# A change to a kernel

A Trainium2 kernel in raw Bass. Each change is traced through the code before it is run; then its result is given, and at the end why.

## The inputs

From the reference program:

~~~python
kernel_name = 'mk_dlrm_tower_d1_rec_r8_52bc2c'
~~~

The reference program's inputs, by name, type and shape:

~~~text
dense_ctx: float32 [2048, 16]
ids: int32 [2048, 32]
tbl_0: float32 [1250, 64]
tbl_1: float32 [1000, 64]
tbl_2: float32 [125000, 64]
tbl_3: float32 [1000, 64]
tbl_4: float32 [125000, 64]
tbl_5: float32 [1250, 64]
tbl_6: float32 [12500, 64]
tbl_7: float32 [125000, 64]
tbl_8: float32 [1000, 64]
tbl_9: float32 [1250, 64]
tbl_10: float32 [1250, 64]
tbl_11: float32 [12500, 64]
tbl_12: float32 [12500, 64]
tbl_13: float32 [1000, 64]
tbl_14: float32 [1250, 64]
tbl_15: float32 [12500, 64]
tbl_16: float32 [12500, 64]
tbl_17: float32 [1000, 64]
tbl_18: float32 [1000, 64]
tbl_19: float32 [12500, 64]
tbl_20: float32 [12500, 64]
tbl_21: float32 [1000, 64]
tbl_22: float32 [12500, 64]
tbl_23: float32 [1000, 64]
tbl_24: float32 [1250, 64]
tbl_25: float32 [1000, 64]
tbl_26: float32 [1250, 64]
tbl_27: float32 [1250, 64]
tbl_28: float32 [1000, 64]
tbl_29: float32 [1250, 64]
tbl_30: float32 [1000, 64]
tbl_31: float32 [1000, 64]
W_top1: float32 [544, 512]
b_top1: float32 [512]
W_top2: float32 [512, 256]
b_top2: float32 [256]
W_top3: float32 [256, 1]
L0_rec_kernels: float32 [496, 64, 64]
~~~

## The kernel

This version passes the check below.

~~~python
from contextlib import ExitStack
import concourse.bass as bass
from concourse import mybir
ALU = mybir.AluOpType
AXIS = mybir.AxisListType
ACT = mybir.ActivationFunctionType
F32 = mybir.dt.float32
F32R = mybir.dt.float32r
I32 = mybir.dt.int32
P = 128
FEATURES = 32
D = 64
BATCH = 2048
DENSE = 16
H1 = 512
H2 = 256
CHUNK = 512
CHUNKS = BATCH // CHUNK
TILES = CHUNK // P
ROWS = FEATURES // 2
UNITS = [(m, a) for r in range(0, ROWS, 2) for m, n in ((r, r), (r + 1, r + 2)) for a in range(n)]
NU = len(UNITS)
NB = NU // 2
LEFT = FEATURES - 1
KGROUPS = 2 * NU
KBLOCK = 4
KBLOCKS = KGROUPS // KBLOCK
KCOLS = KBLOCK * P
KSLOTS = 4
GSLOTS = 4
XSLOTS = 4
TSLOTS = 3
PSLOTS = 4
ZGROUPS = 64
ZBANKS = KGROUPS // ZGROUPS + 1
EXTRA = DENSE + FEATURES
def unit_lefts(u):
    m, a = UNITS[u]
    return (2 * (m - 1), 2 * m) if a == m else (2 * a, 2 * a + 1)
def unit_rights(u):
    m, a = UNITS[u]
    return (m - 1, m) if a == m else (m, m)
def last_unit(m):
    return UNITS.index((m | 1, m | 1))
def block_unit(b):
    return (KBLOCK * (b + 1) - 1) // 2
K_ORDER = (*range(ZBANKS - 2), ZBANKS - 1, ZBANKS - 2)
MLP_STEPS = ("h1 first", "h1 second", "h2", "y")
MLP_AT = {0: "h1 first", 2: "h1 second", 5: "h2", 8: "y"}
EXTRA_AT = NU - 8
STEPS_FIRST, STEPS_LATER = 2, 1
EAGER_FIRST, EAGER_LATER = 5, 6
K_ROUND_LEAD, K_SPLIT_LEAD = 5, 3
def chunk_order(first):
    order = []
    steps = []
    def turn(m):
        while steps and steps[0][1] < (m - 3 if steps[0][0] == "sum z" else 2 * (m - 3)):
            order.append(steps.pop(0))
        order.append(("turn", m))
        steps.extend([("sum z", m)] + [("split", f) for f in (2 * m, 2 * m + 1) if f < LEFT])
        if m < (EAGER_FIRST if first else EAGER_LATER):
            order.extend(steps)
            steps.clear()
    turn(0)
    turn(1)
    for u, (m, a) in enumerate(UNITS):
        if first:
            if m + 1 < ROWS and a == max(0, m - 3):
                turn(m + 1)
        else:
            if u in MLP_AT:
                order.append(("mlp", MLP_AT[u]))
            if u == 0:
                turn(2)
            if m + 2 < ROWS and a == 0:
                turn(m + 2)
        while any(step in steps for step in [("split", f) for f in unit_lefts(u)]):
            order.append(steps.pop(0))
        order.append(("unit", u))
        if u % 2:
            if first:
                for what, lead in (("split k", K_SPLIT_LEAD), ("round k", K_ROUND_LEAD)):
                    if KSLOTS <= (u + lead) // 2 < KBLOCKS:
                        order.append((what, (u + lead) // 2))
            for _ in range(STEPS_FIRST if first else STEPS_LATER):
                if steps:
                    order.append(steps.pop(0))
        if u % 2 == 1 and u >= 3:
            order.append(("sum", (u - 3) // 2))
        if u == EXTRA_AT:
            order += steps + [("extra", 0)]
            steps.clear()
    return order + [("sum", NB - 1)]
def psum_slots(first):
    users = [e for e in chunk_order(first) if e[0] in ("unit", "mlp")]
    return {e: (n % TSLOTS, users[n - TSLOTS] if n >= TSLOTS else None) for n, e in enumerate(users)}
K_BY_POOL = tuple(b for b in range(36, 54))
def wait_k_split(eng, k_split, k_split_by_pool, b):
    by_pool = sum(other <= b for other in K_BY_POOL)
    if b in K_BY_POOL:
        eng.wait_ge(k_split_by_pool, by_pool)
    else:
        eng.wait_ge(k_split, b + 1 - by_pool)
def wait(eng, sem, c, per_chunk, n):
    if isinstance(c, int) and c * per_chunk + n <= 0:
        return
    eng.wait_ge(sem, c * per_chunk + n)
def program(nc, ids, dense, tables, kg, w1, w2, columns, y):
    ctx = ExitStack()
    with ctx:
        def sb(name, shape, dt=F32):
            return ctx.enter_context(nc.sbuf_tensor(name, shape, dt))
        def sem(name):
            return ctx.enter_context(nc.semaphore(name))
        x_hi = sb("x_hi", [P, LEFT, CHUNK], F32R)
        x_lo = sb("x_lo", [P, LEFT, CHUNK], F32R)
        x_pair = sb("x_pair", [P, XSLOTS, CHUNK])
        x_rows = sb("x_rows", [P, GSLOTS, TILES, 2 * D])
        k_ring = sb("k_ring", [P, KSLOTS, KCOLS], F32R)
        product = sb("product", [P, PSLOTS, 2, CHUNK])
        w1_sb = sb("w1_sb", [P, ZBANKS, H1])
        w2_sb = sb("w2_sb", [P, H1 // P, H2])
        columns_sb = sb("columns_sb", [P, H1 // P + 2 * (H2 // P)])
        b1_sb, b2_sb, w3_sb = columns_sb[:, 0:4], columns_sb[:, 4:6], columns_sb[:, 6:8]
        z_sb = sb("z_sb", [P, ZBANKS, CHUNK])
        h1_sb = sb("h1_sb", [P, H1 // P, CHUNK])
        h2_sb = sb("h2_sb", [P, H2 // P, CHUNK])
        ident = sb("ident", [P, P])
        selector = sb("selector", [P, 62])
        ids_sb = sb("ids_sb", [P, FEATURES * TILES], I32)
        extra_sb = sb("extra_sb", [P, TILES, EXTRA])
        k_raw = h1_sb
        y_sb = h1_sb[0:1, 0, :]
        ps_t = ctx.enter_context(nc.psum_tensor("ps_t", [P, 2 * TSLOTS, CHUNK], F32))
        ps_z = ctx.enter_context(nc.psum_tensor("ps_z", [P, CHUNK], F32))
        ps_x = ctx.enter_context(nc.psum_tensor("ps_x", [P, CHUNK], F32))
        k_store = nc.dram_tensor("k_store", (P, KGROUPS * P), F32, kind="Internal").ap()
        weights_in = sem("weights_in")
        ones_set = sem("ones_set")
        consts_set = sem("consts_set")
        selector_set = sem("selector_set")
        ids_in = sem("ids_in")
        dense_in = sem("dense_in")
        gathered = [sem(f"gathered{s}") for s in range(GSLOTS)]
        may_gather = sem("may_gather")
        turned = sem("turned")
        hi_ready = sem("hi_ready")
        lo_ready = sem("lo_ready")
        x_ready = sem("x_ready")
        pair_ready = sem("pair_ready")
        k_raw_in = [sem(f"k_raw_in{s}") for s in range(KSLOTS)]
        k_hi_ready = sem("k_hi_ready")
        k_split = sem("k_split")
        k_split_by_pool = sem("k_split_by_pool")
        k_stored = [sem(f"k_stored{s}") for s in range(KSLOTS)]
        k_loaded = [sem(f"k_loaded{s}") for s in range(KSLOTS)]
        t_ready = sem("t_ready")
        product_ready = sem("product_ready")
        sums_done = sem("sums_done")
        z_summed = sem("z_summed")
        extra_turned = sem("extra_turned")
        extra_copied = sem("extra_copied")
        z_copied = sem("z_copied")
        h1_summed = sem("h1_summed")
        h1_ready = sem("h1_ready")
        h2_summed = sem("h2_summed")
        h2_ready = sem("h2_ready")
        y_summed = sem("y_summed")
        y_ready = sem("y_ready")
        y_stored = sem("y_stored")
        WEIGHTS = 3 * 16
        block = ctx.enter_context(nc.Block())
        @block.sync
        def _(sp):
            for b in range(KBLOCKS + 2):
                if b < KBLOCKS:
                    if b >= KSLOTS:
                        wait_k_split(sp, k_split, k_split_by_pool, b - KSLOTS)
                    for half in range(2):
                        sp.dma_start(k_raw[half * D:half * D + D, b % KSLOTS, :],
                                     kg[:, b * KCOLS:(b + 1) * KCOLS]).then_inc(k_raw_in[b % KSLOTS], 16)
                if b == 1:
                    sp.dma_start(w1_sb[:], w1.rearrange("(k p) n -> p k n", p=P)).then_inc(weights_in, 16)
                    sp.dma_start(w2_sb[:], w2.rearrange("(k p) n -> p k n", p=P)).then_inc(weights_in, 16)
                    sp.dma_start(columns_sb[:], columns).then_inc(weights_in, 16)
                if b >= 2:
                    o = b - 2
                    wait_k_split(sp, k_split, k_split_by_pool, o)
                    sp.dma_start(k_store[:, o * KCOLS:(o + 1) * KCOLS],
                                 k_ring[:, o % KSLOTS, :].bitcast(F32)).then_inc(k_stored[o % KSLOTS], 16)
            for s in range(KSLOTS):
                sp.wait_ge(k_stored[s], 16 * (KBLOCKS // KSLOTS))
            with sp.Fori(1, CHUNKS) as c:
                for b in range(KBLOCKS):
                    if b < KSLOTS:
                        wait(sp, t_ready, c - 1, NU, block_unit(KBLOCKS + b - KSLOTS) + 1)
                    else:
                        wait(sp, t_ready, c, NU, block_unit(b - KSLOTS) + 1)
                    sp.dma_start(k_ring[:, b % KSLOTS, :].bitcast(F32),
                                 k_store[:, b * KCOLS:(b + 1) * KCOLS]).then_inc(k_loaded[b % KSLOTS], 16)
        def chunk_pool(pool, c, first):
            def gather(m):
                if m >= GSLOTS:
                    wait(pool, turned, c, ROWS, m - GSLOTS + 1)
                    wait(pool, z_summed, c, ROWS, m - GSLOTS + 1)
                pool.sem_inc(may_gather, 1)
                for f in (2 * m, 2 * m + 1):
                    for t in range(TILES):
                        n = f * TILES + t
                        at = (f % 2) * D
                        nc.gpsimd.indirect_dma_start(
                            x_rows[:, m % GSLOTS, t, at:at + D], None, tables[f],
                            bass.IndirectOffsetOnAxis(ap=ids_sb[:, n:n + 1], axis=0),
                        ).then_inc(gathered[m % GSLOTS], 16)
            pool.dma_start(ids_sb[:], ids[bass.ds(c * P, P), :]).then_inc(ids_in, 16)
            wait(pool, ids_in, c, 16, 16)
            for m in range(GSLOTS):
                gather(m)
            splits = 0
            for what, n in chunk_order(first):
                if what == "sum z" and n + GSLOTS < ROWS:
                    if splits:
                        pool.wait_ge(k_split_by_pool, splits)
                    gather(n + GSLOTS)
                    m = n + GSLOTS
                elif what == "split k" and n in K_BY_POOL:
                    pool.wait_ge(gathered[m % GSLOTS], 32 * TILES * (m // GSLOTS + 1))
                    pool.wait_ge(k_hi_ready, n + 1)
                    splits += 1
                    nc.gpsimd.tensor_tensor(k_ring[D:P, n % KSLOTS, :], k_raw[D:P, n % KSLOTS, :],
                                            k_ring[D:P, n % KSLOTS, :], ALU.subtract,
                                            ).then_inc(k_split_by_pool, 1)
            if first:
                pool.wait_ge(k_split_by_pool, splits)
            wait(pool, extra_turned, c, 1, 0)
            pool.dma_start(extra_sb[:, :, 0:DENSE],
                           dense[bass.ds(c * P, P), :].rearrange("p (t k) -> p t k", k=DENSE),
                           ).then_inc(dense_in, 16)
            wait(pool, turned, c, ROWS, ROWS)
            wait(pool, z_summed, c, ROWS, ROWS)
        @block.gpsimd
        def _(pool):
            nc.gpsimd.memset(ident[:], 1.0).then_inc(ones_set, 1)
            pool.wait_ge(ones_set, 1)
            nc.gpsimd.affine_select(out=ident[:], in_=ident[:], compare_op=ALU.is_equal, fill=0.0, base=0,
                                    pattern=[[-1, P]], channel_multiplier=1).then_inc(consts_set, 1)
            pool.wait_ge(consts_set, 1)
            chunk_pool(pool, 0, True)
            with pool.Fori(1, CHUNKS) as c:
                chunk_pool(pool, c, False)
        def chunk_tensor(pe, c, first):
            slots = psum_slots(first)
            def turn(m):
                uses = ROWS // GSLOTS
                wait(pe, gathered[m % GSLOTS], c, 32 * TILES * uses, 32 * TILES * (m // GSLOTS + 1))
                wait(pe, pair_ready, c, ROWS, m)
                if m == 0:
                    wait(pe, extra_copied, c, 1, 0)
                for t in range(TILES):
                    ins = pe.transpose(ps_x[:, t * P:(t + 1) * P], x_rows[:, m % GSLOTS, t, :], ident[:])
                ins.then_inc(turned, 1)
            def slot_free(user):
                slot, before = slots[user]
                if before is None:
                    wait(pe, product_ready, c, NU, 0)
                elif before[0] == "unit":
                    wait(pe, product_ready, c, NU, before[1] + 1)
                elif before[1] == "h1 first":
                    wait(pe, h1_ready, c, H1 // P, 2 - H1 // P)
                elif before[1] == "h1 second":
                    wait(pe, h1_ready, c, H1 // P, 0)
                elif before[1] == "h2":
                    wait(pe, h2_ready, c, H2 // P, 0)
                else:
                    wait(pe, y_ready, c, 1, 0)
                return slot
            def stage1(u):
                m, a = UNITS[u]
                slot = slot_free(("unit", u))
                if a == m:
                    wait(pe, x_ready, c, LEFT, 2 * m + 1)
                elif a == m - 1:
                    wait(pe, x_ready, c, LEFT, 2 * m)
                for g, left in enumerate(unit_lefts(u)):
                    b, at = divmod(2 * u + g, KBLOCK)
                    if at == 0:
                        if first:
                            wait_k_split(pe, k_split, k_split_by_pool, b)
                        else:
                            wait(pe, k_loaded[b % KSLOTS], c - 1, 16 * (KBLOCKS // KSLOTS),
                                 16 * (b // KSLOTS + 1))
                    weights = k_ring[:, b % KSLOTS, at * P:(at + 1) * P]
                    bank = ps_t[:, 2 * slot + g, :]
                    pe.matmul(bank, weights, x_hi[:, left, :], start=True, stop=False)
                    ins = pe.matmul(bank, weights, x_lo[:, left, :], start=False, stop=True)
                ins.then_inc(t_ready, 1)
            def stage2(n):
                wait(pe, product_ready, c, NU, 2 * n + 2)
                bank, at = divmod(4 * n, ZGROUPS)
                if at == 0:
                    wait(pe, z_copied, c, ZBANKS - 1, bank)
                pair = at // 4
                for k in range(4):
                    ins = pe.matmul(ps_z[32 * k:32 * k + 32, :], selector[:, 30 - 2 * pair:62 - 2 * pair],
                                    product[:, (2 * n + k // 2) % PSLOTS, k % 2, :],
                                    start=(pair == 0), stop=(pair == ZGROUPS // 4 - 1))
                ins.then_inc(sums_done, 1)
            def turn_extra():
                wait(pe, dense_in, c, 16, 16)
                wait(pe, z_summed, c, ROWS, ROWS)
                wait(pe, pair_ready, c, ROWS, ROWS)
                for t in range(TILES):
                    ins = pe.matmul(ps_x[0:EXTRA, t * P:(t + 1) * P], extra_sb[:, t, :], ident[:],
                                    start=(t == 0), stop=(t == TILES - 1))
                ins.then_inc(extra_turned, 1)
            for what, n in chunk_order(first):
                if what == "turn":
                    turn(n)
                elif what == "unit":
                    stage1(n)
                elif what == "sum":
                    stage2(n)
                elif what == "mlp":
                    mlp_tensor(pe, c - 1, n, slot_free((what, n)))
                elif what == "extra":
                    turn_extra()
        def mlp_tensor(pe, c, step, slot):
            if step in ("h1 first", "h1 second"):
                for bank in range(2):
                    n = bank + 2 * (step == "h1 second")
                    for k in K_ORDER:
                        rows = EXTRA if k == ZBANKS - 1 else P
                        if n == 0 and k < ZBANKS - 1:
                            wait(pe, z_copied, c, ZBANKS - 1, k + 1)
                        elif n == 0:
                            wait(pe, extra_copied, c, 1, 1)
                        ins = pe.matmul(ps_t[:, 2 * slot + bank, :], w1_sb[0:rows, k, n * P:(n + 1) * P],
                                        z_sb[0:rows, k, :], start=(k == K_ORDER[0]), stop=(k == K_ORDER[-1]))
                    ins.then_inc(h1_summed, 1)
            elif step == "h2":
                for n in range(H2 // P):
                    for k in range(H1 // P):
                        if n == 0:
                            wait(pe, h1_ready, c, H1 // P, k + 1)
                        ins = pe.matmul(ps_t[:, 2 * slot + n, :], w2_sb[:, k, n * P:(n + 1) * P],
                                        h1_sb[:, k, :], start=(k == 0), stop=(k == H1 // P - 1))
                    ins.then_inc(h2_summed, 1)
            else:
                for k in range(H2 // P):
                    wait(pe, h2_ready, c, H2 // P, k + 1)
                    ins = pe.matmul(ps_t[0:1, 2 * slot, :], w3_sb[:, k:k + 1], h2_sb[:, k, :],
                                    start=(k == 0), stop=(k == H2 // P - 1))
                ins.then_inc(y_summed, 1)
        @block.tensor
        def _(pe):
            pe.wait_ge(consts_set, 1)
            pe.wait_ge(selector_set, 3)
            chunk_tensor(pe, 0, True)
            pe.wait_ge(weights_in, WEIGHTS)
            with pe.Fori(1, CHUNKS) as c:
                chunk_tensor(pe, c, False)
            pe.wait_ge(product_ready, CHUNKS * NU)
            for slot, step in enumerate(MLP_STEPS):
                if slot >= TSLOTS:
                    pe.wait_ge(h1_ready, CHUNKS * (H1 // P))
                mlp_tensor(pe, CHUNKS - 1, step, slot % TSLOTS)
        def chunk_vector(dve, c, first):
            slots = psum_slots(first)
            def sum_z(m):
                uses = ROWS // GSLOTS
                wait(dve, gathered[m % GSLOTS], c, 32 * TILES * uses, 32 * TILES * (m // GSLOTS + 1))
                if m == 0:
                    wait(dve, extra_turned, c, 1, 0)
                rows = x_rows[:, m % GSLOTS, :, :].rearrange("p t (f d) -> p t f d", d=D)
                at = DENSE + 2 * m
                dve.tensor_reduce(extra_sb[:, :, at:at + 2], rows, AXIS.X, ALU.add).then_inc(z_summed, 1)
            def split_x(f):
                lanes = slice((f % 2) * D, (f % 2) * D + D)
                wait(dve, hi_ready, c, LEFT, f + 1)
                dve.tensor_tensor(x_lo[lanes, f, :], x_pair[lanes, (f // 2) % XSLOTS, :], x_hi[lanes, f, :],
                                  ALU.subtract).then_inc(lo_ready, 1)
            def split_k(b):
                dve.wait_ge(k_hi_ready, b + 1)
                dve.tensor_tensor(k_ring[D:P, b % KSLOTS, :], k_raw[D:P, b % KSLOTS, :],
                                  k_ring[D:P, b % KSLOTS, :], ALU.subtract).then_inc(k_split, 1)
            def multiply(u):
                m, a = UNITS[u]
                wait(dve, t_ready, c, NU, u + 1)
                if a == 0:
                    wait(dve, pair_ready, c, ROWS, m + 1)
                if u >= PSLOTS:
                    wait(dve, sums_done, c, NB, (u - PSLOTS) // 2 + 1)
                elif u == 0 and not first:
                    wait(dve, sums_done, c, NB, 0)
                slot = 2 * slots[("unit", u)][0]
                if a == m:
                    right = x_pair[:, (m - 1) % XSLOTS:(m - 1) % XSLOTS + 2, :]
                else:
                    right = x_pair[:, m % XSLOTS:m % XSLOTS + 1, :].to_broadcast([P, 2, CHUNK])
                ins = dve.tensor_tensor(product[:, u % PSLOTS, :, :], ps_t[:, slot:slot + 2, :], right, ALU.mult)
                ins.then_inc(product_ready, 1)
            if first:
                for b in range(KSLOTS):
                    split_k(b)
            for what, n in chunk_order(first):
                if what == "sum z":
                    sum_z(n)
                elif what == "split":
                    split_x(n)
                elif what == "split k" and n not in K_BY_POOL:
                    split_k(n)
                elif what == "unit":
                    multiply(n)
        @block.vector
        def _(dve):
            dve.memset(selector[:], 0.0).then_inc(selector_set, 1)
            dve.wait_ge(selector_set, 1)
            dve.memset(selector[0:D, 30:31], 1.0).then_inc(selector_set, 1)
            dve.memset(selector[D:P, 31:32], 1.0).then_inc(selector_set, 1)
            chunk_vector(dve, 0, True)
            with dve.Fori(1, CHUNKS) as c:
                chunk_vector(dve, c, False)
        def chunk_scalar(act, c, first):
            slots = psum_slots(first)
            def copy_x(m):
                wait(act, turned, c, ROWS, m + 1)
                if m >= XSLOTS:
                    wait(act, product_ready, c, NU, last_unit(m - XSLOTS) + 1)
                elif m == 0 and not first:
                    wait(act, product_ready, c, NU, 0)
                pair = x_pair[:, m % XSLOTS, :]
                act.copy(pair, ps_x[:]).then_inc(pair_ready, 1)
                wait(act, pair_ready, c, ROWS, m + 1)
                features = range(2 * m, min(2 * m + 2, LEFT))
                for f in features:
                    lanes = slice((f % 2) * D, (f % 2) * D + D)
                    act.copy(x_hi[lanes, f, :], pair[lanes, :]).then_inc(hi_ready, 1)
                for f in features:
                    lanes, far = slice((f % 2) * D, (f % 2) * D + D), slice((1 - f % 2) * D, (1 - f % 2) * D + D)
                    act.copy(x_hi[far, f, :], pair[lanes, :])
            def copy_lo(f):
                lanes, far = slice((f % 2) * D, (f % 2) * D + D), slice((1 - f % 2) * D, (1 - f % 2) * D + D)
                wait(act, lo_ready, c, LEFT, f + 1)
                act.copy(x_lo[far, f, :], x_lo[lanes, f, :]).then_inc(x_ready, 1)
            def round_k(b):
                wait(act, k_raw_in[b % KSLOTS], 0, 0, 32 * (b // KSLOTS + 1))
                if b >= KSLOTS:
                    act.wait_ge(t_ready, block_unit(b - KSLOTS) + 1)
                    act.wait_ge(k_stored[b % KSLOTS], 16 * (b // KSLOTS))
                act.copy(k_ring[:, b % KSLOTS, :], k_raw[:, b % KSLOTS, :]).then_inc(k_hi_ready, 1)
            def copy_z(k):
                wait(act, sums_done, c, NB, (k + 1) * ZGROUPS // 4)
                act.copy(z_sb[:, k, :], ps_z[:]).then_inc(z_copied, 1)
            if first:
                for b in range(KSLOTS):
                    round_k(b)
            for what, n in chunk_order(first):
                if what == "turn":
                    copy_x(n)
                elif what == "split":
                    copy_lo(n)
                elif what == "round k":
                    round_k(n)
                elif what == "sum" and (n + 1) % (ZGROUPS // 4) == 0:
                    copy_z((n + 1) // (ZGROUPS // 4) - 1)
                elif what == "mlp":
                    mlp_scalar(act, c - 1, n, slots[(what, n)][0])
                elif what == "extra":
                    wait(act, extra_turned, c, 1, 1)
                    act.copy(z_sb[0:EXTRA, ZBANKS - 1, :], ps_x[0:EXTRA, :]).then_inc(extra_copied, 1)
                    if not first:
                        wait(act, y_stored, c, 16, 0)
        def mlp_scalar(act, c, step, slot):
            if step in ("h1 first", "h1 second"):
                for bank in range(2):
                    n = bank + 2 * (step == "h1 second")
                    wait(act, h1_summed, c, H1 // P, n + 1)
                    act.activation(h1_sb[:, n, :], ps_t[:, 2 * slot + bank, :], ACT.Relu,
                                   bias=b1_sb[:, n:n + 1]).then_inc(h1_ready, 1)
            elif step == "h2":
                for n in range(H2 // P):
                    wait(act, h2_summed, c, H2 // P, n + 1)
                    act.activation(h2_sb[:, n, :], ps_t[:, 2 * slot + n, :], ACT.Relu,
                                   bias=b2_sb[:, n:n + 1]).then_inc(h2_ready, 1)
            else:
                wait(act, y_summed, c, 1, 1)
                act.copy(y_sb, ps_t[0:1, 2 * slot, :]).then_inc(y_ready, 1)
                wait(act, y_ready, c, 1, 1)
                act.dma_start(y[:, bass.ds(c * CHUNK, CHUNK)], y_sb).then_inc(y_stored, 16)
        @block.scalar
        def _(act):
            chunk_scalar(act, 0, True)
            act.wait_ge(weights_in, WEIGHTS)
            with act.Fori(1, CHUNKS) as c:
                chunk_scalar(act, c, False)
            for slot, step in enumerate(MLP_STEPS):
                mlp_scalar(act, CHUNKS - 1, step, slot % TSLOTS)
            act.wait_ge(y_stored, 16 * CHUNKS)
def pair_index(i, j):
    return i * (FEATURES - 1) - i * (i - 1) // 2 + j - i - 1
def kernel(**inputs):
    import numpy as np
    import concourse.bacc as bacc
    from concourse.bass_utils import run_bass_kernel_spmd
    k = np.asarray(inputs["L0_rec_kernels"])
    kg = np.zeros((D, KGROUPS, 2, D), k.dtype)
    w1 = np.asarray(inputs["W_top1"])
    w1_rows = np.zeros((ZBANKS * P, H1), w1.dtype)
    for u in range(NU):
        for g in range(2):
            n = 2 * u + g
            row = (n // ZGROUPS) * P + (n % 4) * 32 + 2 * ((n % ZGROUPS) // 4)
            for half in range(2):
                i, j = unit_lefts(u)[g], 2 * unit_rights(u)[g] + half
                if i < j:
                    kg[:, n, half] = k[pair_index(i, j)]
                    w1_rows[row + half] = w1[FEATURES + pair_index(i, j)]
    extra = (ZBANKS - 1) * P
    w1_rows[extra:extra + DENSE] = w1[-DENSE:]
    w1_rows[extra + DENSE:extra + EXTRA] = w1[:FEATURES]
    ids = np.asarray(inputs["ids"]).reshape(CHUNKS, TILES, P, FEATURES).transpose(0, 2, 3, 1)
    dense = np.asarray(inputs["dense_ctx"]).reshape(CHUNKS, TILES, P, DENSE).transpose(0, 2, 1, 3)
    columns = np.concatenate([np.asarray(inputs[n]).reshape(-1, P) for n in ("b_top1", "b_top2", "W_top3")]).T
    arrays = {
        "ids": np.ascontiguousarray(ids).reshape(CHUNKS * P, FEATURES * TILES),
        "dense": np.ascontiguousarray(dense).reshape(CHUNKS * P, TILES * DENSE),
        "kg": kg.reshape(D, KGROUPS * P),
        "w1": w1_rows,
        "w2": np.asarray(inputs["W_top2"]),
        "columns": np.ascontiguousarray(columns),
    }
    for f in range(FEATURES):
        arrays[f"tbl_{f}"] = np.asarray(inputs[f"tbl_{f}"])
    nc = bacc.Bacc("TRN2", target_bir_lowering=False, num_devices=1)
    ap = {n: nc.dram_tensor(n, v.shape, mybir.dt.from_np(v.dtype), kind="ExternalInput").ap()
          for n, v in arrays.items()}
    y = nc.dram_tensor("y", (1, BATCH), F32, kind="ExternalOutput").ap()
    program(nc, ap["ids"], ap["dense"], [ap[f"tbl_{f}"] for f in range(FEATURES)], ap["kg"],
            ap["w1"], ap["w2"], ap["columns"], y)
    result = run_bass_kernel_spmd(nc, [arrays], core_ids=[0])
    return result.results[0]["y"].reshape(BATCH, 1)
~~~

## The check

Each version is built for the chip and then run in the instruction-level simulator with its race detector on. The run must end, and the outputs must be finite and agree with the reference within bounds. A version can fail by a data race, a semaphore race, a deadlock, NaN or inf, wrong values, a read of memory that it has not written, or a refusal by the build. The simulator fills memory that was never written with NaN and refuses most reads of bytes that still belong to an earlier tile. The race detector takes semaphore waits and drains, with what follows from them, as order. Queue order serves between TensorE's matmuls and transposes, except in the row-tile case below; on another engine it does not order a compute instruction's write after an earlier compute instruction's read, whatever the distance. It also counts as data races, when nothing orders them, two engines on one PSUM bank and 32-partition quadrant, reads included; two matmuls from different row tiles of one tiling mode into one bank and quadrant; and two Pool instructions in which different Q7 cores both read or both write the same 16 partitions, the cores being counted from each operand's start partition. A wait on an engine's compute instruction covers its earlier compute instructions. Most reads of SBUF or PSUM bytes last written under another tensor's name are refused, padding included.

## Change 1, to the kernel above

~~~diff
--- before.py
+++ after.py
@@ -50,9 +50,20 @@
 EXTRA_AT = NU - 8
 STEPS_FIRST, STEPS_LATER = 2, 1
 EAGER_FIRST, EAGER_LATER = 5, 6
-K_ROUND_LEAD, K_SPLIT_LEAD = 5, 3
+KPAIRS = KBLOCKS // 2
+RAWSLOTS = 4
+TURN_LATER = {1: 1, 8: 2}
+TURN_EARLY = 12
+K_HEAD, K_BEHIND = [], {}
+for _s in range(KPAIRS):
+    for _event, _u in ((("round k", _s), 4 * _s - 9), (("split k", _s), 4 * _s - 7),
+                       (("fill k", 2 * _s), 4 * _s - 5), (("fill k", 2 * _s + 1), 4 * _s - 3)):
+        if _u < 0:
+            K_HEAD.append(_event)
+        else:
+            K_BEHIND.setdefault(_u, []).append(_event)
 def chunk_order(first):
-    order = []
+    order = list(K_HEAD) if first else []
     steps = []
     def turn(m):
         while steps and steps[0][1] < (m - 3 if steps[0][0] == "sum z" else 2 * (m - 3)):
@@ -63,45 +74,38 @@
             order.extend(steps)
             steps.clear()
     turn(0)
+    if not first:
+        order.append(("last sum", NB - 1))
     turn(1)
     for u, (m, a) in enumerate(UNITS):
         if first:
-            if m + 1 < ROWS and a == max(0, m - 3):
+            if m + 1 < ROWS and a == (max(0, m - 3) if m < TURN_EARLY else 0):
                 turn(m + 1)
         else:
             if u in MLP_AT:
                 order.append(("mlp", MLP_AT[u]))
             if u == 0:
                 turn(2)
-            if m + 2 < ROWS and a == 0:
+            if m + 2 < ROWS and u == UNITS.index((m, TURN_LATER.get(m, 0))):
                 turn(m + 2)
         while any(step in steps for step in [("split", f) for f in unit_lefts(u)]):
             order.append(steps.pop(0))
         order.append(("unit", u))
+        if u % 2 == 1 and u >= 3:
+            order.append(("sum", (u - 3) // 2))
         if u % 2:
             if first:
-                for what, lead in (("split k", K_SPLIT_LEAD), ("round k", K_ROUND_LEAD)):
-                    if KSLOTS <= (u + lead) // 2 < KBLOCKS:
-                        order.append((what, (u + lead) // 2))
+                order += K_BEHIND.get(u, [])
             for _ in range(STEPS_FIRST if first else STEPS_LATER):
                 if steps:
                     order.append(steps.pop(0))
-        if u % 2 == 1 and u >= 3:
-            order.append(("sum", (u - 3) // 2))
         if u == EXTRA_AT:
             order += steps + [("extra", 0)]
             steps.clear()
-    return order + [("sum", NB - 1)]
+    return order
 def psum_slots(first):
     users = [e for e in chunk_order(first) if e[0] in ("unit", "mlp")]
     return {e: (n % TSLOTS, users[n - TSLOTS] if n >= TSLOTS else None) for n, e in enumerate(users)}
-K_BY_POOL = tuple(b for b in range(36, 54))
-def wait_k_split(eng, k_split, k_split_by_pool, b):
-    by_pool = sum(other <= b for other in K_BY_POOL)
-    if b in K_BY_POOL:
-        eng.wait_ge(k_split_by_pool, by_pool)
-    else:
-        eng.wait_ge(k_split, b + 1 - by_pool)
 def wait(eng, sem, c, per_chunk, n):
     if isinstance(c, int) and c * per_chunk + n <= 0:
         return
@@ -131,6 +135,8 @@
         ids_sb = sb("ids_sb", [P, FEATURES * TILES], I32)
         extra_sb = sb("extra_sb", [P, TILES, EXTRA])
         k_raw = h1_sb
+        k_lo = h1_sb[:].bitcast(F32R)
+        k_hi = h2_sb[:].bitcast(F32R)
         y_sb = h1_sb[0:1, 0, :]
         ps_t = ctx.enter_context(nc.psum_tensor("ps_t", [P, 2 * TSLOTS, CHUNK], F32))
         ps_z = ctx.enter_context(nc.psum_tensor("ps_z", [P, CHUNK], F32))
@@ -149,10 +155,10 @@
         lo_ready = sem("lo_ready")
         x_ready = sem("x_ready")
         pair_ready = sem("pair_ready")
-        k_raw_in = [sem(f"k_raw_in{s}") for s in range(KSLOTS)]
+        k_raw_in = [sem(f"k_raw_in{s}") for s in range(RAWSLOTS)]
         k_hi_ready = sem("k_hi_ready")
         k_split = sem("k_split")
-        k_split_by_pool = sem("k_split_by_pool")
+        k_filled = sem("k_filled")
         k_stored = [sem(f"k_stored{s}") for s in range(KSLOTS)]
         k_loaded = [sem(f"k_loaded{s}") for s in range(KSLOTS)]
         t_ready = sem("t_ready")
@@ -173,22 +179,23 @@
         block = ctx.enter_context(nc.Block())
         @block.sync
         def _(sp):
-            for b in range(KBLOCKS + 2):
-                if b < KBLOCKS:
-                    if b >= KSLOTS:
-                        wait_k_split(sp, k_split, k_split_by_pool, b - KSLOTS)
+            for s in range(KPAIRS + RAWSLOTS - 1):
+                if s < KPAIRS:
+                    if s >= RAWSLOTS:
+                        sp.wait_ge(k_filled, 2 * (s - RAWSLOTS) + 2)
                     for half in range(2):
-                        sp.dma_start(k_raw[half * D:half * D + D, b % KSLOTS, :],
-                                     kg[:, b * KCOLS:(b + 1) * KCOLS]).then_inc(k_raw_in[b % KSLOTS], 16)
-                if b == 1:
+                        b = 2 * s + half
+                        sp.dma_start(k_raw[half * D:half * D + D, s % RAWSLOTS, :],
+                                     kg[:, b * KCOLS:(b + 1) * KCOLS]).then_inc(k_raw_in[s % RAWSLOTS], 16)
+                if s == 1:
                     sp.dma_start(w1_sb[:], w1.rearrange("(k p) n -> p k n", p=P)).then_inc(weights_in, 16)
                     sp.dma_start(w2_sb[:], w2.rearrange("(k p) n -> p k n", p=P)).then_inc(weights_in, 16)
                     sp.dma_start(columns_sb[:], columns).then_inc(weights_in, 16)
-                if b >= 2:
-                    o = b - 2
-                    wait_k_split(sp, k_split, k_split_by_pool, o)
-                    sp.dma_start(k_store[:, o * KCOLS:(o + 1) * KCOLS],
-                                 k_ring[:, o % KSLOTS, :].bitcast(F32)).then_inc(k_stored[o % KSLOTS], 16)
+                if s >= RAWSLOTS - 1:
+                    for b in (2 * (s - RAWSLOTS + 1), 2 * (s - RAWSLOTS + 1) + 1):
+                        sp.wait_ge(k_filled, b + 1)
+                        sp.dma_start(k_store[:, b * KCOLS:(b + 1) * KCOLS],
+                                     k_ring[:, b % KSLOTS, :].bitcast(F32)).then_inc(k_stored[b % KSLOTS], 16)
             for s in range(KSLOTS):
                 sp.wait_ge(k_stored[s], 16 * (KBLOCKS // KSLOTS))
             with sp.Fori(1, CHUNKS) as c:
@@ -199,7 +206,7 @@
                         wait(sp, t_ready, c, NU, block_unit(b - KSLOTS) + 1)
                     sp.dma_start(k_ring[:, b % KSLOTS, :].bitcast(F32),
                                  k_store[:, b * KCOLS:(b + 1) * KCOLS]).then_inc(k_loaded[b % KSLOTS], 16)
-        def chunk_pool(pool, c, first):
+        def chunk_pool(pool, c):
             def gather(m):
                 if m >= GSLOTS:
                     wait(pool, turned, c, ROWS, m - GSLOTS + 1)
@@ -215,24 +222,8 @@
                         ).then_inc(gathered[m % GSLOTS], 16)
             pool.dma_start(ids_sb[:], ids[bass.ds(c * P, P), :]).then_inc(ids_in, 16)
             wait(pool, ids_in, c, 16, 16)
-            for m in range(GSLOTS):
+            for m in range(ROWS):
                 gather(m)
-            splits = 0
-            for what, n in chunk_order(first):
-                if what == "sum z" and n + GSLOTS < ROWS:
-                    if splits:
-                        pool.wait_ge(k_split_by_pool, splits)
-                    gather(n + GSLOTS)
-                    m = n + GSLOTS
-                elif what == "split k" and n in K_BY_POOL:
-                    pool.wait_ge(gathered[m % GSLOTS], 32 * TILES * (m // GSLOTS + 1))
-                    pool.wait_ge(k_hi_ready, n + 1)
-                    splits += 1
-                    nc.gpsimd.tensor_tensor(k_ring[D:P, n % KSLOTS, :], k_raw[D:P, n % KSLOTS, :],
-                                            k_ring[D:P, n % KSLOTS, :], ALU.subtract,
-                                            ).then_inc(k_split_by_pool, 1)
-            if first:
-                pool.wait_ge(k_split_by_pool, splits)
             wait(pool, extra_turned, c, 1, 0)
             pool.dma_start(extra_sb[:, :, 0:DENSE],
                            dense[bass.ds(c * P, P), :].rearrange("p (t k) -> p t k", k=DENSE),
@@ -246,9 +237,20 @@
             nc.gpsimd.affine_select(out=ident[:], in_=ident[:], compare_op=ALU.is_equal, fill=0.0, base=0,
                                     pattern=[[-1, P]], channel_multiplier=1).then_inc(consts_set, 1)
             pool.wait_ge(consts_set, 1)
-            chunk_pool(pool, 0, True)
+            chunk_pool(pool, 0)
             with pool.Fori(1, CHUNKS) as c:
-                chunk_pool(pool, c, False)
+                chunk_pool(pool, c)
+        def stage2(pe, c, n):
+            wait(pe, product_ready, c, NU, 2 * n + 2)
+            bank, at = divmod(4 * n, ZGROUPS)
+            if at == 0:
+                wait(pe, z_copied, c, ZBANKS - 1, bank)
+            pair = at // 4
+            for k in range(4):
+                ins = pe.matmul(ps_z[32 * k:32 * k + 32, :], selector[:, 30 - 2 * pair:62 - 2 * pair],
+                                product[:, (2 * n + k // 2) % PSLOTS, k % 2, :],
+                                start=(pair == 0), stop=(pair == ZGROUPS // 4 - 1))
+            ins.then_inc(sums_done, 1)
         def chunk_tensor(pe, c, first):
             slots = psum_slots(first)
             def turn(m):
@@ -286,7 +288,7 @@
                     b, at = divmod(2 * u + g, KBLOCK)
                     if at == 0:
                         if first:
-                            wait_k_split(pe, k_split, k_split_by_pool, b)
+                            pe.wait_ge(k_filled, b + 1)
                         else:
                             wait(pe, k_loaded[b % KSLOTS], c - 1, 16 * (KBLOCKS // KSLOTS),
                                  16 * (b // KSLOTS + 1))
@@ -295,17 +297,6 @@
                     pe.matmul(bank, weights, x_hi[:, left, :], start=True, stop=False)
                     ins = pe.matmul(bank, weights, x_lo[:, left, :], start=False, stop=True)
                 ins.then_inc(t_ready, 1)
-            def stage2(n):
-                wait(pe, product_ready, c, NU, 2 * n + 2)
-                bank, at = divmod(4 * n, ZGROUPS)
-                if at == 0:
-                    wait(pe, z_copied, c, ZBANKS - 1, bank)
-                pair = at // 4
-                for k in range(4):
-                    ins = pe.matmul(ps_z[32 * k:32 * k + 32, :], selector[:, 30 - 2 * pair:62 - 2 * pair],
-                                    product[:, (2 * n + k // 2) % PSLOTS, k % 2, :],
-                                    start=(pair == 0), stop=(pair == ZGROUPS // 4 - 1))
-                ins.then_inc(sums_done, 1)
             def turn_extra():
                 wait(pe, dense_in, c, 16, 16)
                 wait(pe, z_summed, c, ROWS, ROWS)
@@ -320,7 +311,9 @@
                 elif what == "unit":
                     stage1(n)
                 elif what == "sum":
-                    stage2(n)
+                    stage2(pe, c, n)
+                elif what == "last sum":
+                    stage2(pe, c - 1, n)
                 elif what == "mlp":
                     mlp_tensor(pe, c - 1, n, slot_free((what, n)))
                 elif what == "extra":
@@ -360,6 +353,7 @@
             pe.wait_ge(weights_in, WEIGHTS)
             with pe.Fori(1, CHUNKS) as c:
                 chunk_tensor(pe, c, False)
+            stage2(pe, CHUNKS - 1, NB - 1)
             pe.wait_ge(product_ready, CHUNKS * NU)
             for slot, step in enumerate(MLP_STEPS):
                 if slot >= TSLOTS:
@@ -380,10 +374,10 @@
                 wait(dve, hi_ready, c, LEFT, f + 1)
                 dve.tensor_tensor(x_lo[lanes, f, :], x_pair[lanes, (f // 2) % XSLOTS, :], x_hi[lanes, f, :],
                                   ALU.subtract).then_inc(lo_ready, 1)
-            def split_k(b):
-                dve.wait_ge(k_hi_ready, b + 1)
-                dve.tensor_tensor(k_ring[D:P, b % KSLOTS, :], k_raw[D:P, b % KSLOTS, :],
-                                  k_ring[D:P, b % KSLOTS, :], ALU.subtract).then_inc(k_split, 1)
+            def split_k(s):
+                dve.wait_ge(k_hi_ready, s + 1)
+                dve.tensor_tensor(k_lo[:, s % RAWSLOTS, :], k_raw[:, s % RAWSLOTS, :], k_hi[:, s % 2, :],
+                                  ALU.subtract).then_inc(k_split, 1)
             def multiply(u):
                 m, a = UNITS[u]
                 wait(dve, t_ready, c, NU, u + 1)
@@ -400,15 +394,12 @@
                     right = x_pair[:, m % XSLOTS:m % XSLOTS + 1, :].to_broadcast([P, 2, CHUNK])
                 ins = dve.tensor_tensor(product[:, u % PSLOTS, :, :], ps_t[:, slot:slot + 2, :], right, ALU.mult)
                 ins.then_inc(product_ready, 1)
-            if first:
-                for b in range(KSLOTS):
-                    split_k(b)
             for what, n in chunk_order(first):
                 if what == "sum z":
                     sum_z(n)
                 elif what == "split":
                     split_x(n)
-                elif what == "split k" and n not in K_BY_POOL:
+                elif what == "split k":
                     split_k(n)
                 elif what == "unit":
                     multiply(n)
@@ -421,6 +412,9 @@
             chunk_vector(dve, 0, True)
             with dve.Fori(1, CHUNKS) as c:
                 chunk_vector(dve, c, False)
+        def copy_z(act, c, k):
+            wait(act, sums_done, c, NB, (k + 1) * ZGROUPS // 4)
+            act.copy(z_sb[:, k, :], ps_z[:]).then_inc(z_copied, 1)
         def chunk_scalar(act, c, first):
             slots = psum_slots(first)
             def copy_x(m):
@@ -443,18 +437,20 @@
                 lanes, far = slice((f % 2) * D, (f % 2) * D + D), slice((1 - f % 2) * D, (1 - f % 2) * D + D)
                 wait(act, lo_ready, c, LEFT, f + 1)
                 act.copy(x_lo[far, f, :], x_lo[lanes, f, :]).then_inc(x_ready, 1)
-            def round_k(b):
-                wait(act, k_raw_in[b % KSLOTS], 0, 0, 32 * (b // KSLOTS + 1))
+            def round_k(s):
+                act.wait_ge(k_raw_in[s % RAWSLOTS], 32 * (s // RAWSLOTS + 1))
+                if s >= 2:
+                    act.wait_ge(k_filled, 2 * s - 2)
+                act.copy(k_hi[:, s % 2, :], k_raw[:, s % RAWSLOTS, :]).then_inc(k_hi_ready, 1)
+            def fill_k(b):
+                s, half = divmod(b, 2)
+                act.wait_ge(k_split, s + 1)
                 if b >= KSLOTS:
                     act.wait_ge(t_ready, block_unit(b - KSLOTS) + 1)
                     act.wait_ge(k_stored[b % KSLOTS], 16 * (b // KSLOTS))
-                act.copy(k_ring[:, b % KSLOTS, :], k_raw[:, b % KSLOTS, :]).then_inc(k_hi_ready, 1)
-            def copy_z(k):
-                wait(act, sums_done, c, NB, (k + 1) * ZGROUPS // 4)
-                act.copy(z_sb[:, k, :], ps_z[:]).then_inc(z_copied, 1)
-            if first:
-                for b in range(KSLOTS):
-                    round_k(b)
+                near, far = slice(half * D, half * D + D), slice(D - half * D, P - half * D)
+                act.copy(k_ring[near, b % KSLOTS, :], k_hi[near, s % 2, :])
+                act.copy(k_ring[far, b % KSLOTS, :], k_lo[near, s % RAWSLOTS, :]).then_inc(k_filled, 1)
             for what, n in chunk_order(first):
                 if what == "turn":
                     copy_x(n)
@@ -462,8 +458,12 @@
                     copy_lo(n)
                 elif what == "round k":
                     round_k(n)
+                elif what == "fill k":
+                    fill_k(n)
                 elif what == "sum" and (n + 1) % (ZGROUPS // 4) == 0:
-                    copy_z((n + 1) // (ZGROUPS // 4) - 1)
+                    copy_z(act, c, (n + 1) // (ZGROUPS // 4) - 1)
+                elif what == "last sum":
+                    copy_z(act, c - 1, ZBANKS - 2)
                 elif what == "mlp":
                     mlp_scalar(act, c - 1, n, slots[(what, n)][0])
                 elif what == "extra":
@@ -494,6 +494,7 @@
             act.wait_ge(weights_in, WEIGHTS)
             with act.Fori(1, CHUNKS) as c:
                 chunk_scalar(act, c, False)
+            copy_z(act, CHUNKS - 1, ZBANKS - 2)
             for slot, step in enumerate(MLP_STEPS):
                 mlp_scalar(act, CHUNKS - 1, step, slot % TSLOTS)
             act.wait_ge(y_stored, 16 * CHUNKS)
~~~

### Trace

1. The diff, in order.
- Constants: KPAIRS, RAWSLOTS=4, TURN_LATER, TURN_EARLY, and tables K_HEAD/K_BEHIND that place round, split and fill events.
- `chunk_order`: head events, new turn positions, "sum" before the steps, and sum 63 moved into the next chunk as "last sum".
- `K_BY_POOL` and `wait_k_split` are removed.
- New views: `k_lo` on h1_sb, `k_hi` on h2_sb. Semaphore `k_filled` replaces `k_split_by_pool`.
- SP: pair loads into h1_sb, stores gated on `k_filled`.
- Pool: no splits, plain gather loop.
- PE: `stage2` takes c, first-chunk weight wait on `k_filled`, trailing `stage2`.
- DVE: in-place pair split.
- ACT: `round_k`, new `fill_k`, `copy_z` taking c, trailing `copy_z`.

2. Sizes. UNITS has sum(2r+2) over r=0,2..14 = 128 entries, so NB=64, KBLOCKS=64, KPAIRS=32, ZBANKS=5. `block_unit(b)` = 2b+1. Block b feeds units 2b and 2b+1.

3. K event order. Round s sits at 4s-9, split s at 4s-7, fill b at 2b-5. The head is round0, split0, fill0, fill1, round1, split1, fill2, round2. Behind u=1: fill3, split2. Behind u=3: fill4, round3. Last: round31 at 115, split31 at 117, fill62 at 119, fill63 at 121. Unit 126 is the first to need block 63, and unit 6 the first to need block 3. Every u is odd and at most 121, so no event is lost.

4. Can ACT overwrite `k_hi[s%2]` too soon? `act.wait_ge(k_filled, 2 * s - 2)` covers fills 0..2s-3, both fills of pair s-2. Each had waited `k_split` ≥ s-1, so DVE's read is covered. The first copy of a fill has no increment, but a wait on an ACT compute instruction covers its earlier compute instructions. Round3 needs 4, and fill3 is at u=1. Round2 needs 2, and fill1 is already in the head. No self-deadlock.

5. Split and fill reads. DVE waits `k_hi_ready` ≥ s+1, so ACT's read of k_raw is finished before the in-place write of the same elements. Both inputs and the output start at partition 0. The fill waits `k_split` ≥ s+1, which also orders ACT's read after ACT's own write of k_hi, through DVE. The views keep the tensors h1_sb and h2_sb, so names agree.

6. Fill placement. Half 0: near 0:64, far 64:128, so hi is above and lo below. Half 1: near 64:128, far 0:64, swapped. Do swapped halves spoil the product? `copy_x` writes x_hi to both lanes and far, and `copy_lo` does the same for x_lo. The contraction is symmetric in the halves, giving (hi+lo)·(x_hi+x_lo). The values stay right. Starts 0 and 64 with 64 partitions match the existing copies.

7. k_ring reuse. Fill b waits `t_ready` ≥ 2b-6, i.e. units up to 2b-7, the last reader of block b-4. It also waits `k_stored[b%4]` ≥ 16*(b//4). Fill 4 waits 2 and 16; fill 63 waits 120 and 240. Together these close ring WAR against PE and against the store DMA.

8. SP. Step s loads pair s after `k_filled` ≥ 2s-6 (s≥4), the fills of pair s-4, which are the last readers of that slot. Each slot use adds 32 to `k_raw_in`, and ACT waits for 32*(s//4+1) in full. Step s then stores pair s-3 after b+1 fills. Last step s=34 stores pair 31. Is there a cycle? Fill 4 needs store 0, issued at step 3 after load 3, which has no `k_filled` wait. Fill b needs store b-4 at step p+3, p=(b-4)//2, whose load waits for `k_filled` ≥ 2p, earlier fills only. Each slot totals 16 stores, so the final wait of 256 can be met. No cycle appears.

9. Reuse of h1_sb and h2_sb by the MLP in chunk 1. ACT waits `h1_summed`, and PE had already waited `k_filled` ≥ 64 for block 63. Hence all fill reads and, through them, all splits precede the writes. h2 writes follow the same chain.

10. Chunk 1 loads of k_ring. SP waits every `k_stored` at 256, then `t_ready` at (c-1)*128+2(60+b)+2. This covers ACT's last fills as well as PE's reads.

11. Pool. The removed code held waits for the splits only. `gather(m)` keeps `turned` and `z_summed` ≥ m-3. Does sum z(m-4) always precede turn(m) on DVE? The helper pops while `steps[0][1] < m - 3`, so yes. ids_sb reuse is still closed by the final waits on ROWS.

12. Turn positions. `copy_x(m)` waits product `last_unit(m-4)`. First chunk: turn13 at (12,0) needs (9,9); turn14 at (13,0) needs (11,11); turn15 at (14,0), unit 98, needs (11,11). Later: turn3 at (1,1) needs none; turn4 at (2,0) needs (1,1), one unit before; turn10 at (8,2) needs (7,7). All lie earlier. The entries (1,1) and (8,2) exist in UNITS. Pair 3 is turned before unit (3,0). All turns precede EXTRA_AT=120.

13. Moved sums. Sum n follows unit 2n+3 and needs products through unit 2n+1. The ACT `copy_z(0)` now sits at u=33 before that point's fill19. PE needs only block 16 by then, filled behind u=27, so ACT blocking on `sums_done` ≥ 16 is harmless.

14. Last sum. n=63 gives bank 3, at=60, pair 15, stop=True. PE in chunk c does turn(0), then `stage2(pe, c - 1, n)` waiting `product_ready` (c-1)*128+128; DVE had all earlier sums it needs (unit 127 needs 62). ACT does copy_x(0), the eager copy_lo steps, then `copy_z(act, c - 1, ZBANKS - 2)`. DVE's unit 0 waits `sums_done` ≥ 64c, so product slots 0..3 are safe. PE's sum 0 waits `z_copied` ≥ 4c, which protects ps_z. MLP "h1 first" waits 4(c-1)+4, produced before it in the shared order. Could z_sb[3] still be in use by the previous MLP? Its readers ran early in chunk c-1 on PE, and `sums_done` at 64c comes after them.

15. Tail. `stage2` with c=3 waits 512, `copy_z` waits `sums_done` 256, and z_copied reaches 16, as the MLP needs. The final MLP uses slots 0,1,2,0 as before. The order of PSUM users within a chunk is unchanged.

16. Space: no new SBUF or PSUM tensor and one semaphore swapped for another. The reinterpreted views are 4-byte, so sizes and alignment hold.

17. Weighing. No fault found. The riskiest new access is ACT's rewriting of `k_hi` while DVE or earlier fills read it, closed by `act.wait_ge(k_filled, 2 * s - 2)`; next is the deferred last sum, closed by `z_copied` and `sums_done`. The forecast is a pass, with residual risk in how the build treats the bitcast views.

Verdict before the run: it passes the check (chance of passing: 88 in 100).

### Result

The version passed the check.

## Why change 1 passed

A near version failed with a data race:

~~~text
RaceCondition: Single-core race (core 0)
WRITE(h2_sb) without proper synchronization with prior op READ(h2_sb) which is Activation instruction #50, but this WRITE is only synchronized with Activation instructions through #45.
Prior Instruction I-5917 : ACT TensorCopy wait:S[k_stored1]>=16 out=[dt.float32r@k_ring_set+131584:[[2048, 64], [1, 512]]] in=[dt.float32r@h2_sb_set+65536:[[1024, 64], [1, 512]]] 
Current Instruction I-5925 : ACT TensorCopy wait:S[k_raw_in0]>=64 out=[dt.float32r@h2_sb_set:[[1024, 128], [1, 512]]] in=[dt.float32@h1_sb_set:[[2048, 128], [1, 512]]]  update:S[k_hi_ready]++1
Prior Instruction Traceback:
  File 
~~~

From that version to this one (the hunks that bear on the fault; 16 others are left out):

~~~diff
--- before.py
+++ after.py
@@ -447,12 +440,10 @@
             def round_k(s):
                 act.wait_ge(k_raw_in[s % RAWSLOTS], 32 * (s // RAWSLOTS + 1))
+                if s >= 2:
+                    act.wait_ge(k_filled, 2 * s - 2)
                 act.copy(k_hi[:, s % 2, :], k_raw[:, s % RAWSLOTS, :]).then_inc(k_hi_ready, 1)
             def fill_k(b):
                 s, half = divmod(b, 2)
-                by_pool = sum(other <= s for other in K_BY_POOL)
-                if s in K_BY_POOL:
-                    act.wait_ge(k_split_by_pool, by_pool)
-                else:
-                    act.wait_ge(k_split, s + 1 - by_pool)
+                act.wait_ge(k_split, s + 1)
                 if b >= KSLOTS:
                     act.wait_ge(t_ready, block_unit(b - KSLOTS) + 1)
~~~

In pair s, ACT rounds into `k_hi[:, s % 2, :]`, so it overwrites the slot that both fills of pair s-2 read on the same engine. The given check says that queue order on ACT does not order a write after an earlier read. The line that keeps this right is `act.wait_ge(k_filled, 2 * s - 2)`. The first copy of a fill has no increment, but the second has `.then_inc(k_filled, 1)`, and a wait on a compute instruction covers the engine's earlier compute instructions.

The near version's `round_k` lacks that wait. Its current instruction waits `S[k_raw_in0]>=64` and writes slot 0 of h2_sb, so it is round 4. Its prior instruction waits `S[k_stored1]>=16` and reads from partition 64 into ring slot 1, so it is the first copy of fill 5, in pair 2. Fill 5 sits behind unit 5 and round 4 behind unit 7. In the near version nothing covers that read, with ACT known only through #45 and the read at #50. In the passing version round 4 waits for `k_filled` of 6, which means fills 0 to 5.

The Trainium skill calls the ScalarE queue strict FIFO, but gives no completion rule for a write after a read. Harm on a chip is unclear and not run.

The trace in hindsight. The forecast was right. Step 4 decided it: it asked whether ACT could overwrite `k_hi[s%2]` too soon, closed that with the `k_filled` wait and accounted for the fill copy without an increment. That is exactly the near version's race. Recounted: NB is 64, KPAIRS is 32, fill b sits at 2b-5, fill 63 waits 120 and 240, and the tail waits are 512, 256 and 16. One detail is off, without effect on the forecast: step 6 says that `copy_lo` writes x_lo to both lanes and far, but it writes only `far`, and DVE's `split_x` writes `lanes`; both halves are still filled. The pass settles for the check the doubt in step 17 about the bitcast views, and the deferred last sum of steps 14 and 15. No step rested on left-out lines.

To carry over. When a staging buffer with few slots is written and read by the same non-TensorE engine, check that each rewrite is ordered after the last reader of that slot by waits or an explicit drain, for example by a wait on a semaphore that this reader, or a later compute instruction of its engine, increments; program order alone does not satisfy this check.
